# Two self-attention layers with group normalisation between them, eight images

A Trainium2 kernel in raw Bass, and a series of changes to it. Each change is traced through the code, then its result is given.

The kernel carries eight images of 256 channels and 1024 positions through two attention layers, with a group normalisation between them. TensorE, ScalarE and VectorE walk the same list `STEPS`, and GpSimd keeps an order of its own: TensorE fills score, logit and projection tiles into the PSUM tensor `ring`, ScalarE takes exponentials, VectorE takes maxima, splits values into high and low parts and evacuates results, and GpSimd prepares weights and residuals. `ring` has four slots of two banks each, and slots 2 and 3 also serve as the four accumulation banks `pv_ps`. Tables computed at build time give each entry its slot (`SLOT`), its place in the fill order (`RING_NO`) and the entry it replaces (`BEFORE`), and some entries share a slot as host and guest. Except between `weights` products, TensorE waits on the semaphores of the replaced entry's readers before it writes, and a tile's first reader waits on `ring_ready` or `pv_ready`.

## The inputs

The reference program's inputs, by name, type and shape:

~~~text
x: float32 [8, 256, 32, 32]
L0_conv_Wq: float32 [32, 256]
L0_conv_bq: float32 [32]
L0_conv_Wk: float32 [32, 256]
L0_conv_bk: float32 [32]
L0_conv_Wv: float32 [256, 256]
L0_conv_bv: float32 [256]
L0_conv_gamma: float32 [1]
L1_conv_norm_w: float32 [256]
L1_conv_norm_b: float32 [256]
L1_conv_q_w: float32 [256, 256]
L1_conv_q_b: float32 [256]
L1_conv_k_w: float32 [256, 256]
L1_conv_k_b: float32 [256]
L1_conv_v_w: float32 [256, 256]
L1_conv_v_b: float32 [256]
L1_conv_proj_w: float32 [256, 256]
L1_conv_proj_b: float32 [256]
~~~

## The kernel

This version passes the check below. Parts that the changes do not touch are left out, as marked.

~~~python
from contextlib import ExitStack
import concourse.bass as bass
from concourse import mybir
from concourse.alu_op_type import AluOpType as ALU
F32 = mybir.dt.float32
F32R = mybir.dt.float32r
ACT = mybir.ActivationFunctionType
AX_X = mybir.AxisListType.X
IMAGES, C, N = 8, 256, 1024
P = 128
CT = C // P
TILES = N // P
HALF = 512
HALVES = N // HALF
GROUP = 8
EPS = 1e-5
QK = 32
VW = C + 2
PROBS = 3
PT = 4
BANKS = CT * HALVES
class Step:
    def __init__(self, tile=None, values=None, banks_first=2, slots=(0, 1)):
        self.tile, self.values, self.banks_first, self.slots = tile, values, banks_first, slots
        self.early, self.sides, self.late = [], [], []
        self.early_log = self.log = self.shifts = self.hidden = self.hidden_lo = self.split_x = self.split_x_lo = None
        self.statistics = self.evacuate = self.evacuate_at_once = None
        self.take_weights = self.opening = self.rest = False
    def entries(self):
        return [self.tile] * bool(self.tile) + self.early + self.sides + self.late
PLACE = {("qk", 1, 0): 2, ("value0", 0, 2): 3, ("value0", 0, 3): 0, ("value0", 1, 0): 0, ("value0", 1, 1): 0}
PLACE.update({("weights", 0, m): 3 for m in range(4)})
PLACE.update({("value1", IMAGES - 1, m): m for m in (2, 3)})
PLACE.update({("value1", 0, 0): 2, ("value1", 0, 1): 3, ("value1", 0, 2): 2, ("scores", 2, 5): 3,
              ("value1", 0, 3): 2})
HOST = {("qk", 1, 1): ("qk", 1, 0), ("bias", 0, 0): ("value0", 0, 2),
        ("norm", 0, 0): ("qk", 2, 1), ("norm", 0, 1): ("value0", 2, 0)}
HOST.update({("norm", i, m): ("value0", i + 1, 2 + m) for i in range(1, IMAGES - 1) for m in range(2)})
GUEST = {host: guest for guest, host in HOST.items()}
H_LO_HALVES = (0, IMAGES - 1)
def tiles(kind, image, ks):
    return [(kind, image, k) for k in ks]
def first_image():
    start, scores, opening = Step(slots=(0, 1, 2, 3)), Step(slots=(0, 1, 2)), Step()
    start.sides = tiles("qk", 0, (0, 1)) + tiles("value0", 0, (0, 1))
    scores.late = tiles("scores", 0, (0, 1, 2))
    for m in range(4):
        scores.late += tiles("weights", 0, (m,)) + tiles("scores", 0, (3 + m,))
    scores.late += tiles("scores", 0, (7,))
    scores.take_weights = True
    opening.opening = True
    opening.sides = tiles("qk", 1, (0, 1)) + tiles("value0", 0, (2,))
    opening.late = tiles("shift", 0, (0,))
    steps = [Step(("keys", 0, k), (0, 0, k - 2) if k >= 2 else None) for k in range(TILES)]
    steps[0].sides = tiles("bias", 0, (0,))
    steps[0].rest = True
    for k in range(7):
        steps[k + 1].late = tiles("scores", 1, (k,))
    steps[3].sides = tiles("value0", 0, (3,))
    steps[4].sides = tiles("value0", 1, (0,))
    steps[6].sides = tiles("value0", 1, (1,))
    steps[6].split_x = steps[7].split_x_lo = 2
    s8, s9, s10 = Step(None, (0, 0, 6)), Step(None, (0, 0, 7)), Step(("keys", 1, 1))
    s8.early = tiles("scores", 1, (7,))
    s8.early_log = 1
    s8.late = tiles("value0", 1, (2,))
    s9.sides = tiles("shift", 1, (0,))
    s9.late = tiles("keys", 1, (0,)) + tiles("value0", 1, (3,))
    return [start, scores, opening] + steps + [s8, s9, s10]
def second_image():
    steps = [Step(("keys", 1, k), (0, 1, k - 2), 1) for k in range(2, TILES)]
    steps += [Step(None, (0, 1, 6)), Step(None, (0, 1, 7)), Step()]
    s2, s3, s4, s5, s6, s7, e8, e9, e10 = steps
    s4.statistics = 0
    s4.sides = tiles("qk", 2, (0,))
    s5.sides = tiles("qk", 2, (1,)) + tiles("norm", 0, (0,))
    s6.early = tiles("scores", 2, (0,))
    s6.sides = tiles("value0", 2, (0,)) + tiles("norm", 0, (1,))
    s7.hidden = s7.hidden_lo = 0
    s7.early = tiles("scores", 2, (1,))
    s7.sides = tiles("value0", 2, (1,))
    e8.banks_first = 4
    e8.sides = tiles("query", 0, (0,))
    e8.late = tiles("scores", 2, (2,))
    e9.banks_first = 4
    e9.sides = tiles("query", 0, (1,))
    e9.late = tiles("scores", 2, (3,))
    e10.sides = tiles("value1", 0, (0,)) + tiles("scores", 2, (4,)) + tiles("value1", 0, (1,))
    ones = [Step(("logits", 0, k), (1, 0, k - 2) if k >= 2 else None) for k in range(TILES)]
    ones[0].late = tiles("value1", 0, (2,)) + tiles("scores", 2, (5,))
    ones[1].late = tiles("value1", 0, (3,))
    ones[2].statistics = 1
    ones[3].late = tiles("scores", 2, (6,))
    ones[4].sides = tiles("value0", 2, (2,)) + tiles("norm", 1, (0,))
    ones[4].late = tiles("scores", 2, (7,))
    ones[4].log = ones[5].shifts = 2
    ones[5].sides = tiles("value0", 2, (3,)) + tiles("norm", 1, (1,))
    ones[6].sides = tiles("shift", 2, (0,))
    ones[5].split_x = ones[6].split_x_lo = 3
    return steps + ones
def turn(i):
    steps = [Step() for _ in range(2 * TILES)]
    has = lambda image: 0 <= image < IMAGES
    for s, step in enumerate(steps):
        if s < TILES and has(i):
            step.tile = ("keys", i, s)
        if s >= TILES and has(i - 1):
            step.tile = ("logits", i - 1, s - TILES)
        back = (s - 2) % (2 * TILES)
        layer, image = back // TILES, i - back // TILES - (s < 2)
        if has(image):
            step.values = (layer, image, back % TILES)
        if s < TILES:
            step.banks_first = 1
    if has(i + 1):
        steps[0].late = tiles("qk", i + 1, (0,))
        steps[3].banks_first = 0
        steps[3].sides = tiles("qk", i + 1, (1,))
        for k, s in enumerate((4, 5, 6, 7)):
            steps[s].early = tiles("scores", i + 1, (k,))
        for k, s in enumerate((8, 9, 11, 12)):
            steps[s].late = tiles("scores", i + 1, (4 + k,))
# ... lines 123 to 146 left out
STEPS = first_image() + second_image() + [step for i in range(2, IMAGES + 2) for step in turn(i)]
RING_NO, SLOT, BEFORE, TILE_NO, PHASE_NO = {}, {}, {}, {}, {}
_given, _last = {slot: -1 for slot in range(4)}, {}
for _n, _step in enumerate(STEPS):
    for _entry in _step.entries():
        RING_NO[_entry] = len(RING_NO)
        if _entry in HOST:
            SLOT[_entry], BEFORE[_entry] = SLOT[HOST[_entry]], None
            continue
        _slot = PLACE.get(_entry, min(_step.slots, key=_given.get))
        SLOT[_entry], BEFORE[_entry] = _slot, _last.get(_slot)
        _given[_slot], _last[_slot] = RING_NO[_entry], _entry
        if _entry[0] in ("keys", "logits"):
            TILE_NO[_entry] = len(TILE_NO)
    if _step.values:
        _layer, _image, _k = _step.values
        if _k == 0:
            PHASE_NO[_layer, _image] = len(PHASE_NO)
            for _slot in (2, 3):
                BEFORE[_layer, _image, _slot] = _last.get(_slot)
                _last[_slot] = ("phase", PHASE_NO[_layer, _image], _slot)
        if _k == TILES - 1:
# ... lines 169 to 172 left out
TILE_OF = list(TILE_NO)
def reader(entry):
    kind, image, m = entry
    return {
        "scores": ("scores_exp", image * TILES + m + 1),
        "keys": ("keys_exp", image * TILES + m + 1),
        "logits": ("logits_exp", image * TILES + m + 1),
        "qk": ("qk_split", image * 2 + m + 1),
        "value0": ("value0_split", image * 4 + m - 1) if image or m >= 2 else ("value0_taken", m + 1),
        "query": ("query_split", image * 2 + m + 1),
        "value1": ("v1_full", image * 4 + m + 1),
        "shift": ("shift_read", image + 1),
        "norm": ("norm_read", image * 2 + m + 1),
        "weights": ("weights_read", 2),
        "phase": ("pv_read", image * BANKS + 2 * (m - 1)),
        "bias": ("bias_read", 1),
    }[kind]
def values_done(tile):
    kind, image, k = tile
    phase = PHASE_NO[int(kind == "logits"), image]
    if k == TILES - 1:
        return "pv_ready", phase * BANKS + BANKS
    return "tile_done", phase * (TILES - 1) + k + 1
SEMAPHORES = (
# ... lines 197 to 200 left out
    "x_hi", "x_split", "res0_ready", "res1_ready", "weights_read", "weights_split", "rows_ready", "bias_read",
    "layer0_split", "v0_weights", "small_ready", "ones_ready", "key_hi", "link", "pool_link",
    "wqk_loaded", "wv0_loaded", "weights_loaded", "x_loaded0", "x_loaded1", "x0_loaded", "y_stored")
def build(nc, x, wqk_t, bqk, bk0, wv0_t, bv0, gamma, norm_w, norm_b, wq, bq, wk, bk, wv, bv, wp_t, bp,
          ident, group, y):
    with ExitStack() as ctx:
        def sb(name, shape, dt=F32):
            return ctx.enter_context(nc.sbuf_tensor(name, shape, dt))
        def pair(name, shape):
            return sb(name + "_hi", shape, F32R), sb(name + "_lo", shape, F32R)
# ... lines 211 to 264 left out
        bv_rows, bq_rows = sb("bv_rows", [P, CT, P]), sb("bq_rows", [P, CT, P])
        ones = sb("ones", [P, P])
        ident_s, group_s = sb("ident_s", [P, P]), sb("group_s", [P, P])
        ident_r = sb("ident_r", [P, P], F32R)
        ring = ctx.enter_context(nc.psum_tensor("ring", [P, 4, N], F32))
        pv_ps = ring[:, 2:4].rearrange("p s (h n) -> p (s h) n", h=2)
        def weight_places(slot):
            return [ring[:, slot, j * HALF:(j + 1) * HALF].rearrange("p (t c) -> p t c", t=CT) for j in range(2)]
        def bias_places(slot):
            out = ring[:, slot, HALF:N]
            return out[:, 0:VW], out[:, VW:VW + CT], out[:, VW + CT:VW + 2 * CT]
        def half_place(entry):
            first = HALF * (entry in HOST)
            return ring[:, SLOT[entry], first:first + HALF]
        def x_split(i):
            return (h_hi, h_lo) if i == 1 else (x_hi, x_lo)
        S = {name: ctx.enter_context(nc.semaphore(name)) for name in SEMAPHORES}
        x_loaded = (S["x_loaded0"], S["x_loaded1"])
        def x_loads(i):
            return 16 * (i // 2 + 1)
# ... lines 285 to 305 left out
            def load(i):
                sp.wait_ge(S["res0_ready"], i - 1)
                sp.dma_start(x_in[i % 2][:], x_v[i]).then_inc(x_loaded[i % 2], 16)
            def store(i):
                for b, (half, ct) in enumerate(bank_of):
                    sp.wait_ge(S["pv_read"], PHASE_NO[1, i] * BANKS + b + 1)
                    sp.dma_start(y_v[i][:, ct, half_cols[half]], res1[:, ct, half_cols[half]]).then_inc(S["y_stored"], 16)
# ... lines 313 to 321 left out
        def _(pool):
            G = nc.gpsimd
            links = [0]
            def link(ins):
                links[0] += 1
                ins.then_inc(S["pool_link"], 1)
                pool.wait_ge(S["pool_link"], links[0])
            def first_split_x():
                pool.wait_ge(x_loaded[1], x_loads(1))
                hi, lo = x_split(1)
                for half in range(HALVES):
                    cols = half_cols[half]
                    G.tensor_copy(hi[:, :, cols], x_in[1][:, :, cols]).then_inc(S["x_hi"], 1)
                    pool.wait_ge(S["x_hi"], 2 + half + 1)
                    G.tensor_tensor(lo[:, :, cols], x_in[1][:, :, cols], hi[:, :, cols].bitcast(F32),
                                    ALU.subtract).then_inc(S["x_split"], 1)
            def coefficients(i):
                pool.wait_ge(S["norm_read"], 2 * (i + 1))
                link(G.tensor_tensor(rstd[:], var_eps[:], neg_half[:], ALU.pow))
                link(G.tensor_tensor(norm_a[:], rstd[:], nw_s[:], ALU.mult))
                link(G.tensor_tensor(norm_t[:], group_mean[:], norm_a[:], ALU.mult))
                G.tensor_tensor(norm_c[:], nb_s[:], norm_t[:], ALU.subtract).then_inc(S["coef_ready"], 1)
                pool.wait_ge(S["coef_ready"], i + 1)
            def hidden(i):
                if i > 0:
                    pool.wait_ge(S["h_split"], CT * i)
                for ct in range(CT):
                    G.tensor_scalar(h_f[:, ct], x1[:, ct], norm_a[:, ct:ct + 1], norm_c[:, ct:ct + 1],
                                    ALU.mult, ALU.add).then_inc(S["h_full"], 1)
            def split_hidden(i):
                pool.wait_ge(S["h_full"], CT * i + 1)
                pool.wait_ge(S["h_hi"], CT * i + 1)
                G.tensor_tensor(h_lo[:, 0], h_f[:, 0], h_hi[:, 0].bitcast(F32), ALU.subtract).then_inc(S["h_split"], 1)
            def residual1(i):
                pool.wait_ge(S["bias_read"], 1)
                if i > 0:
                    pool.wait_ge(S["y_stored"], 16 * BANKS * i)
                for ct in range(CT):
                    last = G.tensor_scalar(res1[:, ct], x1[:, ct], unit[:], bp_s[:, ct:ct + 1], ALU.mult, ALU.add)
                last.then_inc(S["res1_ready"], 1)
            def residual0(i):
                if i > 0:
                    pool.wait_ge(S["res1_ready"], i)
                    pool.wait_ge(S["h_hi"], CT * i)
                for ct in range(CT):
                    last = G.tensor_scalar(x1[:, ct], x_in[i % 2][:, ct], unit[:], gbv[:, ct:ct + 1],
                                           ALU.mult, ALU.add)
                last.then_inc(S["res0_ready"], 1)
            def split_value1(i, m):
                pool.wait_ge(S["v1_hi"], 4 * i + m + 1)
                two = slice(2 * m, 2 * m + 2)
                G.tensor_tensor(v1_lo[:, two], v1_f[:, m % 2], v1_hi[:, two].bitcast(F32),
                                ALU.subtract).then_inc(S["value1_split"], 1)
            def small_things():
                for j in range(2):
                    G.memset(k4[j][96:98].bitcast(F32), 1.0).then_inc(S["small_ready"], 1)
                    pool.wait_ge(S["small_ready"], j + 1)
                pool.wait_ge(S["wv0_loaded"], 16 * 4)
                link(G.tensor_copy(wv0_hi[:], wv0_f))
                G.tensor_tensor(wv0_lo[:], wv0_f, wv0_hi[:].bitcast(F32), ALU.subtract).then_inc(S["v0_weights"], 1)
                G.tensor_copy(ident_r[:], ident_s[:]).then_inc(S["small_ready"], 1)
                link(G.tensor_scalar(gbv[:], bv0_s[:], gamma_s[:], None, ALU.mult))
            def first_values0():
                for m in range(2):
                    two = slice(2 * m, 2 * m + 2)
                    pool.wait_ge(S["value0_taken"], m + 1)
                    link(G.tensor_copy(v0_hi[:, two], v1_f[:, m]))
                    G.tensor_tensor(v0_lo[:, two], v1_f[:, m], v0_hi[:, two].bitcast(F32),
                                    ALU.subtract).then_inc(S["value0_first"], 1)
            def bias_rows():
                pool.wait_ge(S["weights_loaded"], 16 * 11)
                for rows, b in ((bv_rows, bv_s), (bq_rows, bq_s)):
                    for ct in range(CT):
                        G.tensor_scalar(rows[:, ct], ones[:], b[:, ct:ct + 1], None,
                                        ALU.mult).then_inc(S["rows_ready"], 1)
            def split_weights():
                pool.wait_ge(S["weights_read"], 2)
                for hi, lo, src in ((wqq_hi[:], wqq_lo[:], wqq_f), (wpv_hi[:, :, 0:C], wpv_lo[:, :, 0:C], wpv_f)):
                    link(G.tensor_copy(hi, src))
                    G.tensor_tensor(lo, src, hi.bitcast(F32), ALU.subtract).then_inc(S["weights_split"], 1)
            G.memset(ones[:], 1.0).then_inc(S["ones_ready"], 1)
            G.memset(neg_half[:], -0.5).then_inc(S["ones_ready"], 1)
            G.memset(unit[:], 1.0).then_inc(S["ones_ready"], 1)
            pool.wait_ge(S["ones_ready"], 3)
            small_things()
            first_values0()
            first_split_x()
            bias_rows()
            pool.wait_ge(S["x0_loaded"], 16)
            pool.wait_ge(x_loaded[0], x_loads(0))
            residual0(0)
            split_weights()
            for i in range(IMAGES):
                coefficients(i)
                if i == 0:
                    pool.wait_ge(S["weights_split"], 2)
                hidden(i)
                if i in H_LO_HALVES:
                    split_hidden(i)
                residual1(i)
                if i + 1 < IMAGES:
                    residual0(i + 1)
                for m in range(4):
                    split_value1(i, m)
        @block.tensor
        def _(pe):
            mm = nc.tensor.matmul
            def wait(name, n):
                pe.wait_ge(S[name], n)
            def wait_read(entry):
                for got in (entry, GUEST[entry]) if entry in GUEST else (entry,):
                    wait(*reader(got))
                    if got[0] == "qk":
                        wait("key_hi", 2 * got[1] + got[2] + 1)
            def three(out, w_hi, w_lo, m_hi, m_lo, first, last):
                mm(out, w_hi, m_hi, start=first, stop=False)
                mm(out, w_hi, m_lo, start=False, stop=False)
                return mm(out, w_lo, m_hi, start=False, stop=last)
            def scores(i, k, out):
                if k == 0:
                    wait("qk_split", 2 * i + 2)
                    wait("key_hi", 2 * i + 2)
                rows = slice(k * P, (k + 1) * P)
                for cols in half_cols:
                    last = mm(out[:, cols], q4[i % 2][0:96, rows], k4[i % 2][0:96, cols], start=True, stop=True)
                return last
            def keys(i, k, out):
                if i < 2 and k == 0:
                    wait("small_ready", 3)
                if k == 0:
                    wait("shift_read", i + 1)
                rows = slice(k * P, (k + 1) * P)
                for cols in half_cols:
                    last = mm(out[:, cols], k4[i % 2][0:98, rows], q4[i % 2][0:98, cols], start=True, stop=True)
                return last
            def logits(i, k, out):
                if k == 0:
                    wait("query_split", 2 * i + 2)
                rows = slice(k * P, (k + 1) * P)
                for cols in half_cols:
                    for ct in range(CT):
                        last = three(out[:, cols], query_hi[:, ct, rows], query_lo[:, ct, rows],
                                     h_hi[:, ct, cols], h_lo[:, ct, cols], ct == 0, ct == CT - 1)
                return last
            def move_shift(i, out):
                if i == 0:
                    wait("small_ready", 3)
                wait("shift_ready", i + 1)
                for k in range(TILES):
                    last = mm(out[0:2, k * P:(k + 1) * P], shift_pair[:, k], ident_r[:], start=True, stop=True)
                return last
            def project_qk(i, m, out):
                if i == 0 and m == 0:
                    wait("layer0_split", 1)
                wait("x_split", 2 * i + m + 1)
                hi, lo = x_split(i)
                for ct in range(CT):
                    last = three(out, wqk_hi[:, ct], wqk_lo[:, ct], hi[:, ct, half_cols[m]],
                                 lo[:, ct, half_cols[m]], ct == 0, ct == CT - 1)
                return last
            def project_value0(i, m, out):
                if i == 0 and m == 0:
                    wait("v0_weights", 1)
                hi, lo = x_split(i)
                for j in range(2):
                    for ct in range(CT):
                        w = (slice(None), ct, slice((2 * m + j) * P, (2 * m + j + 1) * P))
                        last = three(out[:, j * C:(j + 1) * C], hi[w], lo[w], wv0_hi[:, ct], wv0_lo[:, ct],
                                     ct == 0, ct == CT - 1)
                return last
            def project_query(i, m, out):
                if m == 0:
                    wait("h_split", CT * (i + 1))
                    if i == 0:
                        wait("weights_split", 2)
                for cols in half_cols:
                    for ct in range(CT):
                        w = (slice(None), ct, slice(m * P, (m + 1) * P))
                        last = three(out[:, cols], wqq_hi[w], wqq_lo[w], h_hi[:, ct, cols], h_lo[:, ct, cols],
                                     ct == 0, ct == CT - 1)
                return last
            def project_value1(i, m, out):
                if i == 0 and m == 0:
                    wait("bias_read", 1)
                for j in range(2):
                    for ct in range(CT):
                        w = (slice(None), ct, slice((2 * m + j) * P, (2 * m + j + 1) * P))
                        last = three(out[:, j * HALF:j * HALF + VW], h_hi[w], h_lo[w], wpv_hi[:, ct],
                                     wpv_lo[:, ct], ct == 0, ct == CT - 1)
                return last
            def group_sums(i, m, out):
                if m == 0:
                    wait("stats_ready", i + 1)
                else:
                    wait("norm_read", 2 * i + 1)
                return mm(out, group_s[:], mean_var[:, :, 0] if m == 0 else spread[:], start=True, stop=True)
            def weight_products(m, slot):
                if m == 0:
                    wait("weights_loaded", 16 * 11)
                ct = m % CT
                out = weight_places(slot)[m // CT]
                a, b = ((wq_f, wk_f), (wv_f, wp_f))[m // CT]
                for o in range(CT):
                    last = mm(out[:, ct], a[:, o, ct * P:(ct + 1) * P], b[:, o], start=o == 0, stop=o == CT - 1)
                return last
            def bias_products(slot):
                wait("rows_ready", 4)
                value_b_ps, rowk_ps, query_b_ps = bias_places(slot)
                for o in range(CT):
                    mm(value_b_ps[:, 0:C], bv_rows[:, o], wp_f[:, o], start=o == 0, stop=o == CT - 1)
                for j in range(2):
                    for o in range(CT):
                        mm(value_b_ps[:, C + j:C + j + 1], bq_rows[:, o], bk_s[:, o:o + 1],
                           start=o == 0, stop=o == CT - 1)
                for ct in range(CT):
                    for out, w, b in ((rowk_ps, wq_f, bk_s), (query_b_ps, wk_f, bq_s)):
                        for o in range(CT):
                            last = mm(out[:, ct:ct + 1], w[:, o, ct * P:(ct + 1) * P], b[:, o:o + 1],
                                      start=o == 0, stop=o == CT - 1)
                return last
            def fill(entry):
                kind, i, m = entry
                out = ring[:, SLOT[entry]]
                before = BEFORE[entry]
                if before and not (kind == before[0] == "weights"):
                    wait_read(before)
                if kind == "scores":
                    last = scores(i, m, out)
                elif kind == "keys":
                    last = keys(i, m, out)
                elif kind == "logits":
                    last = logits(i, m, out)
                elif kind == "shift":
                    last = move_shift(i, out)
                elif kind == "qk":
                    last = project_qk(i, m, half_place(entry))
                elif kind == "value0":
                    last = project_value0(i, m, out)
                elif kind == "query":
                    last = project_query(i, m, out)
                elif kind == "value1":
                    last = project_value1(i, m, out)
                elif kind == "norm":
                    last = group_sums(i, m, half_place(entry)[:, 0:CT])
                elif kind == "weights":
                    last = weight_products(m, SLOT[entry])
                else:
                    last = bias_products(SLOT[entry])
                last.then_inc(S["ring_ready"], 1)
            def values(tile, banks):
                layer, i, k = tile
                p, phase = TILE_NO[("keys", "logits")[layer], i, k], PHASE_NO[layer, i]
                v_hi, v_lo = ((v0_hi, v0_lo), (v1_hi, v1_lo))[layer]
                if k % 2 == 0 and 0 in banks:
                    if layer == 1:
                        wait("value1_split", 4 * i + k // 2 + 1)
                    elif i == 0 and k < 4:
                        wait("value0_first", k // 2 + 1)
                    else:
                        wait("value0_split", 4 * i + k // 2 - 1)
                if 0 in banks:
                    wait("p_split", p + 1)
                for b in banks:
                    half, ct = bank_of[b]
                    before = BEFORE[layer, i, 2 + b // 2] if k == 0 else None
                    if before and before[0] == "phase":
                        wait("pv_read", before[1] * BANKS + b + 1)
                    elif before and b % 2 == 0:
                        wait_read(before)
                    w, cols = slice(ct * P, (ct + 1) * P), half_cols[half]
                    last = three(pv_ps[:, b], v_hi[:, k, w], v_lo[:, k, w], pt_hi[p % PT][:, cols],
                                 pt_lo[p % PT][:, cols], k == 0, k == TILES - 1)
                    if k == TILES - 1:
                        last.then_inc(S["pv_ready"], 1)
                    elif b == BANKS - 1:
                        last.then_inc(S["tile_done"], 1)
            for now in STEPS:
                if now.tile:
                    fill(now.tile)
                for entry in now.early:
                    fill(entry)
                if now.values:
                    values(now.values, range(now.banks_first))
                for entry in now.sides:
                    fill(entry)
                if now.values:
                    values(now.values, range(now.banks_first, BANKS))
                for entry in now.late:
                    fill(entry)
        @block.scalar
        def _(act):
            copy, activation = nc.scalar.copy, nc.scalar.activation
            nc.scalar.preload_act_table_set("natural_log_exp_and_others")
            def split_x(i):
                for half in range(HALVES):
                    cols = half_cols[half]
                    if i == 0 and half == 0:
                        act.wait_ge(S["x0_loaded"], 16)
                    else:
                        act.wait_ge(x_loaded[i % 2], x_loads(i))
                    copy(x_hi[:, :, cols], x_in[i % 2][:, :, cols]).then_inc(S["x_hi"], 1)
            def hidden(i):
                act.wait_ge(S["coef_ready"], i + 1)
                for ct in range(CT):
                    activation(h_hi[:, ct], x1[:, ct], ACT.Identity, bias=norm_c[:, ct:ct + 1],
                               scale=norm_a[:, ct:ct + 1]).then_inc(S["h_hi"], 1)
            def exponent(tile):
                kind, i, k = tile
                p, slot = TILE_NO[tile], SLOT[tile]
                if p >= PROBS:
                    act.wait_ge(S["p_split"], p - PROBS + 1)
                if kind == "keys":
                    act.wait_ge(S["ring_ready"], RING_NO[tile] + 1)
                    activation(prob[:, p % PROBS], ring[:, slot], ACT.Exp).then_inc(S["keys_exp"], 1)
                else:
                    act.wait_ge(S["logits_max"], i * TILES + k + 1)
                    activation(prob[:, p % PROBS], ring[:, slot], ACT.Exp, bias=neg_max[:, k % 2:k % 2 + 1],
                               accum_out=row_sum[:, k % 2:k % 2 + 1]).then_inc(S["logits_exp"], 1)
            def prob_hi(tile):
                kind, i, k = tile
                p = TILE_NO[tile]
                if p >= PT:
                    name, n = values_done(TILE_OF[p - PT])
                    act.wait_ge(S[name], n)
                if kind == "keys":
                    act.wait_ge(S["keys_exp"], i * TILES + k + 1)
                    copy(pt_hi[p % PT][:], prob[:, p % PROBS]).then_inc(S["p_hi"], 1)
                else:
                    act.wait_ge(S["inv_ready"], i * TILES + k + 1)
                    activation(pt_hi[p % PT][:], prob[:, p % PROBS], ACT.Identity,
                               scale=row_inv[:, k % 2:k % 2 + 1]).then_inc(S["p_hi"], 1)
            def row_sums(entry):
                _, i, k = entry
                slot = SLOT[entry]
                act.wait_ge(S["scores_max"], i * TILES + k + 1)
                activation(ring[:, slot], ring[:, slot], ACT.Exp, bias=neg_max0[:, k:k + 1],
                           accum_out=row_sum0[:, k:k + 1]).then_inc(S["scores_exp"], 1)
            def log_sums(i):
                act.wait_ge(S["scores_exp"], (i + 1) * TILES)
                activation(log_sum0[:], row_sum0[:], ACT.Ln).then_inc(S["log_ready"], 1)
            def shift_rows(entry):
                _, i, _ = entry
                act.wait_ge(S["ring_ready"], RING_NO[entry] + 1)
                copy(q4[i % 2][96:98], ring[0:2, SLOT[entry]]).then_inc(S["shift_read"], 1)
            def project_hi(entry):
                kind, i, m = entry
                out = ring[:, SLOT[entry]]
                if kind == "value1":
                    act.wait_ge(S["v1_full"], 4 * i + m + 1)
# ... lines 671 to 684 left out
            def query_part(entry):
                _, i, m = entry
                act.wait_ge(S["ring_ready"], RING_NO[entry] + 1)
                activation(q4[i % 2][0:64, half_cols[m]], half_place(entry)[0:64], ACT.Identity,
                           bias=bqk_s[0:64]).then_inc(S["qk_hi"], 1)
            def key_part(entry):
                _, i, m = entry
                activation(k4[i % 2][64:96, half_cols[m]], half_place(entry)[96:128], ACT.Identity,
                           bias=bqk_s[96:128]).then_inc(S["key_hi"], 1)
            def opening():
                log_sums(0)
                for m in range(2):
                    query_part(("qk", 1, m))
                shift_rows(("shift", 0, 0))
                key_part(("qk", 1, 0))
            def follow(entry):
                if entry[0] == "keys":
                    exponent(entry)
                    prob_hi(entry)
                elif entry[0] == "scores":
                    row_sums(entry)
                elif entry[0] == "shift":
                    shift_rows(entry)
                else:
                    project_hi(entry)
            split_x(0)
            for now in STEPS:
# ... lines 712 to 715 left out
                if logits:
                    exponent(now.tile)
                elif now.tile:
                    follow(now.tile)
                for entry in now.early:
# ... lines 721 to 739 left out
        def _(dve):
            V = nc.vector
            links = [0]
            def link(ins):
                links[0] += 1
                ins.then_inc(S["link"], 1)
                dve.wait_ge(S["link"], links[0])
            def split(hi, lo, src, scale=1.0):
                link(V.tensor_scalar(hi, src, scale, None, ALU.mult))
                return V.scalar_tensor_tensor(lo, src, scale, hi.bitcast(F32), ALU.mult, ALU.subtract)
            scale = C ** -0.5
            def split_x(i):
                for half in range(HALVES):
                    cols = half_cols[half]
                    dve.wait_ge(S["x_hi"], 2 * i + half + 1)
                    V.tensor_tensor(x_lo[:, :, cols], x_in[i % 2][:, :, cols], x_hi[:, :, cols].bitcast(F32),
                                    ALU.subtract).then_inc(S["x_split"], 1)
            def split_hidden(i):
                for ct in range(1 if i in H_LO_HALVES else 0, CT):
                    dve.wait_ge(S["h_full"], CT * i + ct + 1)
                    dve.wait_ge(S["h_hi"], CT * i + ct + 1)
                    V.tensor_tensor(h_lo[:, ct], h_f[:, ct], h_hi[:, ct].bitcast(F32),
                                    ALU.subtract).then_inc(S["h_split"], 1)
            def first_weights():
                dve.wait_ge(S["wqk_loaded"], 16 * 3)
                split(wqk_hi[:], wqk_lo[:], wqk_f).then_inc(S["layer0_split"], 1)
                split_x(0)
# ... lines 767 to 785 left out
            def project_lo(entry):
                kind, i, m = entry
                out = ring[:, SLOT[entry]]
                if kind in ("value1", "bias"):
                    dve.wait_ge(S["ring_ready"], RING_NO[entry] + 1)
                if kind == "value1":
                    value1(i, m, out)
                if kind == "bias":
                    biases(SLOT[entry])
                if kind == "query":
                    dve.wait_ge(S["query_hi"], 2 * i + m + 1)
# ... lines 797 to 806 left out
            def key_part(entry):
                _, i, m = entry
                dve.wait_ge(S["ring_ready"], RING_NO[entry] + 1)
                k, cols, out = k4[i % 2], half_cols[m], half_place(entry)
                link(V.tensor_scalar(k[0:32, cols], out[64:96], bqk_s[64:96], None, ALU.add))
                V.scalar_tensor_tensor(k[32:64, cols], out[64:96], bk0_s[:], k[0:32, cols].bitcast(F32),
                                       ALU.add, ALU.subtract)
            def query_part(entry):
                _, i, m = entry
                q, cols, out = q4[i % 2], half_cols[m], half_place(entry)
                dve.wait_ge(S["qk_hi"], 2 * i + m + 1)
                V.scalar_tensor_tensor(q[64:96, cols], out[0:32], bqk_s[0:32], q[0:32, cols].bitcast(F32),
                                       ALU.add, ALU.subtract).then_inc(S["qk_split"], 1)
            def take_weights():
                dve.wait_ge(S["ring_ready"], RING_NO["weights", 0, 3] + 1)
                wqq_ps, wpv_ps = weight_places(SLOT["weights", 0, 3])
                V.tensor_scalar(wqq_f, wqq_ps, scale, None, ALU.mult).then_inc(S["weights_read"], 1)
                V.tensor_copy(wpv_f, wpv_ps).then_inc(S["weights_read"], 1)
            def opening():
                key_part(("qk", 1, 0))
                shifts(0)
                key_part(("qk", 1, 1))
                for m in range(2):
                    query_part(("qk", 1, m))
            def row_max(entry):
                kind, i, k = entry
                src = ring[:, SLOT[entry]]
                dve.wait_ge(S["ring_ready"], RING_NO[entry] + 1)
                if kind == "scores":
                    V.tensor_reduce(neg_max0[:, k:k + 1], src, AX_X, ALU.max, negate=True).then_inc(S["scores_max"], 1)
                else:
                    link(V.tensor_reduce(neg_raw[:, k % 2:k % 2 + 1], src, AX_X, ALU.max, negate=True))
                    V.tensor_scalar(neg_max[:, k % 2:k % 2 + 1], neg_raw[:, k % 2:k % 2 + 1], row_const[:, k:k + 1],
                                    row_const[:, k:k + 1], ALU.subtract, ALU.add).then_inc(S["logits_max"], 1)
            def row_inverse(tile):
                _, i, k = tile
                dve.wait_ge(S["logits_exp"], i * TILES + k + 1)
                V.reciprocal(row_inv[:, k % 2:k % 2 + 1], row_sum[:, k % 2:k % 2 + 1]).then_inc(S["inv_ready"], 1)
            def prob_lo(tile):
# ... lines 846 to 848 left out
                dve.wait_ge(S["p_hi"], p + 1)
                if kind == "keys":
                    V.tensor_tensor(lo[:], src, hi[:].bitcast(F32), ALU.subtract).then_inc(S["p_split"], 1)
                else:
# ... lines 853 to 855 left out
            def shifts(i):
                dve.wait_ge(S["log_ready"], i + 1)
                link(V.tensor_tensor(shift[:], neg_max0[:], log_sum0[:], ALU.subtract))
                link(V.tensor_copy(shift_pair[:, :, 0], shift[:]))
                V.tensor_tensor(shift_pair[:, :, 1], shift[:], shift_pair[:, :, 0].bitcast(F32),
                                ALU.subtract).then_inc(S["shift_ready"], 1)
# ... lines 862 to 873 left out
            def evacuate(layer, i):
                first = PHASE_NO[layer, i] * BANKS
                dve.wait_ge(S[("res0_ready", "res1_ready")[layer]], i + 1)
                for b, (half, ct) in enumerate(bank_of):
                    cols = half_cols[half]
                    dve.wait_ge(S["pv_ready"], first + b + 1)
                    if layer == 0:
                        V.scalar_tensor_tensor(x1[:, ct, cols], pv_ps[:, b], gamma_s[:], x1[:, ct, cols],
                                               ALU.mult, ALU.add).then_inc(S["pv_read"], 1)
                    else:
                        V.tensor_tensor(res1[:, ct, cols], pv_ps[:, b], res1[:, ct, cols],
                                        ALU.add).then_inc(S["pv_read"], 1)
            def statistics(i):
                dve.wait_ge(S["pv_read"], PHASE_NO[0, i] * BANKS + BANKS)
                for half in range(HALVES):
                    for ct in range(CT):
                        last = V.bn_stats(bn[:, ct, half * 6:(half + 1) * 6], x1[:, ct, half_cols[half]])
                link(last)
                V.bn_aggr(mean_var[:, 0], bn[:, 0])
                V.bn_aggr(mean_var[:, 1], bn[:, 1]).then_inc(S["stats_ready"], 1)
            def follow(entry):
                if entry[0] == "keys":
                    prob_lo(entry)
                elif entry[0] == "scores":
                    row_max(entry)
                elif entry[0] == "norm":
                    norm(entry)
                else:
                    project_lo(entry)
            first_weights()
            pending = None
            for now in STEPS:
# ... lines 906 to 929 left out
                if logits:
                    row_inverse(now.tile)
                    pending = now.tile
                elif now.tile:
                    follow(now.tile)
                for entry in now.sides + now.late:
# ... lines 936 to 950 left out
def kernel(x, L0_conv_Wq, L0_conv_bq, L0_conv_Wk, L0_conv_bk, L0_conv_Wv, L0_conv_bv, L0_conv_gamma,
# ... lines 952 to 956 left out
    def plain(a):
        return np.ascontiguousarray(np.asarray(a))
    def column(b):
        return plain(np.asarray(b).reshape(-1, P).T)
# ... lines 961 to 975 left out
    args = {name: nc.dram_tensor(f"in_{name}", a.shape, mybir.dt.from_np(a.dtype), kind="ExternalInput").ap()
            for name, a in arrays.items()}
    args["y"] = nc.dram_tensor("out_y", (IMAGES, C, N), F32, kind="ExternalOutput").ap()
# ... lines 979 to 982 left out
~~~

## The check

Each version is built for the chip and then run in the instruction-level simulator with its race detector on. The run must end, and the outputs must be finite and agree with the reference within bounds. A version can fail by a data race (a PSUM bank conflict among them), a semaphore race, a deadlock, NaN or inf, wrong values, a read of memory that it has not written, or a refusal by the build. The simulator fills memory that was never written with NaN and refuses most reads of bytes that still belong to an earlier tile.

## Change 1, to the kernel above

~~~diff
--- before.py
+++ after.py
@@ -25,6 +25,7 @@
         self.early, self.sides, self.late = [], [], []
         self.early_log = self.log = self.shifts = self.hidden = self.hidden_lo = self.split_x = self.split_x_lo = None
         self.statistics = self.evacuate = self.evacuate_at_once = None
+        self.busy_before = self.busy_behind = 0
         self.take_weights = self.opening = self.rest = False
     def entries(self):
         return [self.tile] * bool(self.tile) + self.early + self.sides + self.late
@@ -54,6 +55,7 @@
     steps = [Step(("keys", 0, k), (0, 0, k - 2) if k >= 2 else None) for k in range(TILES)]
     steps[0].sides = tiles("bias", 0, (0,))
     steps[0].rest = True
+    steps[0].busy_before, steps[2].busy_behind = 10, 16
     for k in range(7):
         steps[k + 1].late = tiles("scores", 1, (k,))
     steps[3].sides = tiles("value0", 0, (3,))
@@ -595,9 +597,18 @@
                         last.then_inc(S["pv_ready"], 1)
                     elif b == BANKS - 1:
                         last.then_inc(S["tile_done"], 1)
+            def keep_busy(passes):
+                for _ in range(passes):
+                    mm(ring[:, 3, N - P:N], ones[:], ones[:], start=True, stop=True)
+            wait("ones_ready", 1)
+            keep_busy(48)
             for now in STEPS:
+                if now.busy_before:
+                    keep_busy(now.busy_before)
                 if now.tile:
                     fill(now.tile)
+                if now.busy_behind:
+                    keep_busy(now.busy_behind)
                 for entry in now.early:
                     fill(entry)
                 if now.values:
~~~

The change adds fp32 matmuls of `ones` into `ring[:, 3, N - P:N]`: forty-eight at the start, ten before `("keys", 0, 0)` is filled, and sixteen after `("keys", 0, 2)`. Two things are to be checked: whether the reads of the `weights` products in slot 3 are finished before the ten passes, and whether the reads of the `bias` products are ordered against the sixteen passes into the same bank.

`PLACE` puts the four `weights` products in slot 3, and products 2 and 3 fill columns 512 to 1023, the bank that also holds `N - P:N`. `take_weights` reads it in `V.tensor_copy(wpv_f, wpv_ps)`, the second increment of `weights_read`. In the opening step `("value0", 0, 2)` takes slot 3 with `BEFORE` equal to `("weights", 0, 3)`, so `fill` waits for `weights_read` at 2. The ten passes come after that wait, so these reads are finished.

`("bias", 0, 0)` is the guest of `("value0", 0, 2)`, and `bias_places` puts it from column 512 of slot 3 onward, in the same bank. VectorE calls `biases` once `ring_ready` is 22; the reads are counted by `bias_read`. From that fill to the sixteen passes TensorE waits for `shift_read` at 1, `keys_exp` at 1 and 2, and `qk_split` and `key_hi` at 4, the `qk_split` count coming from VectorE's `opening`, before the bias step.

TensorE's first wait on `bias_read` is inside `values` at bank 2, behind `keep_busy(now.busy_behind)`. The passes may therefore write the bank during VectorE's reads, which the Trainium skill's PSUM page calls a collision even at disjoint columns.

Verdict: it fails with a data race.

Result: the version failed with a data race.

~~~text
PsumBankConflict: PSUM bank conflict (core 0): PE WRITE(ring) and the earlier DVE READ(ring) both use PSUM bank 7, partitions 0-31, and nothing orders them: the earlier instruction is DVE instruction #38 and engine PE is only synchronized with DVE instructions through #29. Two engines may not access one 2048-byte PSUM bank within the same 32-partition quadrant at the same time, reads included and whether or not their bytes overlap (here partitions 0-127 on DVE and 0-127 on PE): the bank is one single-ported RAM per partition and the hardware does not arbitrate. On trn2 the NEFF runs to completion and NRT reports TRAINIUM_NC_ERROR_TYPE_PSUM_COLLISION (NRT_EXEC_COMPLETED_WITH_ERR, code 1004), a colliding read can return corrupted data and a colliding Activation or DVE write is mostly dropped; measured for every pairing of a PE write, an Activation read or write and a DVE read or write in one block, clean across quadrants and across banks. Order the two with a semaphore wait, or put them on different banks. (neuron-cc's scheduler fences such pairs, in a pass concourse does not run; Tile serializes the accesses to each PSUM bank.)
[cut]
~~~

## Change 2, to the kernel above

~~~diff
--- before.py
+++ after.py
@@ -25,6 +25,7 @@
         self.early, self.sides, self.late = [], [], []
         self.early_log = self.log = self.shifts = self.hidden = self.hidden_lo = self.split_x = self.split_x_lo = None
         self.statistics = self.evacuate = self.evacuate_at_once = None
+        self.busy_before = self.busy_behind = 0
         self.take_weights = self.opening = self.rest = False
     def entries(self):
         return [self.tile] * bool(self.tile) + self.early + self.sides + self.late
@@ -595,9 +596,18 @@
                         last.then_inc(S["pv_ready"], 1)
                     elif b == BANKS - 1:
                         last.then_inc(S["tile_done"], 1)
+            def keep_busy(passes):
+                for _ in range(passes):
+                    mm(ring[:, 3, N - P:N], ones[:], ones[:], start=True, stop=True)
+            wait("ones_ready", 1)
+            keep_busy(48)
             for now in STEPS:
+                if now.busy_before:
+                    keep_busy(now.busy_before)
                 if now.tile:
                     fill(now.tile)
+                if now.busy_behind:
+                    keep_busy(now.busy_behind)
                 for entry in now.early:
                     fill(entry)
                 if now.values:
~~~

The change adds `busy_before` and `busy_behind`, both zero in every `Step`, a `keep_busy` function called where they are nonzero, and forty-eight matmuls of `ones` into `ring[:, 3, N - P:N]` ahead of the loop. Two things are to be checked: whether `ones_ready` at 1 means that all of `ones` is written, and whether later products in slot 3 overwrite what the passes leave before anything reads it.

GpSimd's stream opens with `G.memset(ones[:], 1.0)`, and three memsets add 1 each to `ones_ready`. The Trainium skill's GPSIMD page says that an instruction completes only when all eight cores are done, and each core takes its instructions in order. A later memset cannot complete first, so a count of 1 means that the whole `[P, P]` tile is written. No printed wait stands before that memset, and no printed line writes `ones` again.

The forty-eight passes write columns 896 to 1023 of slot 3. Before the weights, that slot takes only `("value0", 0, 1)`, in columns 0 to 511, the other bank. Weight product 3 then writes columns 768 to 1023, and its first matmul has `start=o == 0`, which overwrites what the passes left. `take_weights` reads after `ring_ready` reaches 14, and matmuls complete in program order.

The passes add nothing to `ring_ready`, so the `RING_NO` counts stand, and no accumulation group is open in that bank when they clear its bits. With both attributes 0, the loop issues no pass.

Verdict: it passes the check.

Result: the version passed the check.

## Change 3, to the kernel above

~~~diff
--- before.py
+++ after.py
@@ -428,6 +428,9 @@
             mm = nc.tensor.matmul
             def wait(name, n):
                 pe.wait_ge(S[name], n)
+            def keep_busy(out, passes):
+                for _ in range(passes):
+                    mm(out[:, 0:P], ones[:], ones[:], start=True, stop=True)
             def wait_read(entry):
                 for got in (entry, GUEST[entry]) if entry in GUEST else (entry,):
                     wait(*reader(got))
@@ -595,8 +598,17 @@
                         last.then_inc(S["pv_ready"], 1)
                     elif b == BANKS - 1:
                         last.then_inc(S["tile_done"], 1)
+            wait("ones_ready", 1)
+            keep_busy(ring[:, 3], 48)
             for now in STEPS:
-                if now.tile:
+                if now.tile == ("keys", 0, 0):
+                    wait_read(BEFORE[now.tile])
+                    keep_busy(ring[:, SLOT[now.tile]], 10)
+                if now.values == (0, 0, 0):
+                    fill(now.tile)
+                    wait_read(BEFORE[0, 0, 2])
+                    keep_busy(pv_ps[:, 0], 16)
+                elif now.tile:
                     fill(now.tile)
                 for entry in now.early:
                     fill(entry)
~~~

The change adds matmuls of `ones` into `ring`: forty-eight into slot 3 at the start, ten into the slot of `("keys", 0, 0)`, and sixteen into `pv_ps[:, 0]`, the latter two after a `wait_read`. Two things are to be checked: whether `wait_read(BEFORE[now.tile])` covers every reader of the slot the ten passes write, and whether `wait_read(BEFORE[0, 0, 2])` covers every reader of `pv_ps[:, 0]`.

`("keys", 0, 0)` takes slot 1, and its `BEFORE` is `("scores", 0, 7)`. That tile is read by VectorE's `row_max`, which raises `scores_max` to 8, and then by ScalarE's `row_sums`, which waits for that 8 and raises `scores_exp` to 8. `wait_read` waits for `scores_exp` at 8, so both readers are done before the ten passes. `fill` then overwrites the slot with `start=True`.

`pv_ps[:, 0]` is the first half of slot 2, where `BEFORE[0, 0, 2]` is `("qk", 1, 0)`. ScalarE reads it in `query_part` and `key_part`, VectorE likewise. `wait_read` takes in the guest too, so it ends with `qk_split` and `key_hi` at 4. VectorE's `query_part` waits for `qk_hi`, which counts ScalarE's first read; `key_hi` counts its second. VectorE's `key_part` stands ahead of `query_part` on a strict FIFO queue. All four readers are covered, and `values` later starts bank 0 with `k == 0`.

The forty-eight opening passes use columns 0 to 127 of slot 3, which `("value0", 0, 1)` overwrites. Each tile is still filled once, through the `if` or the `elif`.

Verdict: it passes the check.

Result: the version passed the check.
